# A change to a kernel

A Trainium2 kernel in Tile. Each change is traced through the code before it is run; then its result is given, and at the end why.

## The kernel

This version passes the check below.

~~~python
import math
from contextlib import ExitStack
import numpy as np
import concourse.bass as bass
import concourse.tile as tile
from concourse import mybir
from concourse.masks import make_identity
from concourse._compat import with_exitstack
F32 = mybir.dt.float32
AF = mybir.ActivationFunctionType
ALU = mybir.AluOpType
AX = mybir.AxisListType
PSUM = bass.MemoryType.PSUM
P = 128
EPS = 1e-5
NUM_HEADS = 16
HEAD_DIM = 32
N_GROUP = 4
TOPK_GROUP = 2
TOP_K = 2
def rope_table(seq_len, dim):
    pos = np.arange(seq_len, dtype=np.float32)[:, None]
    div = np.exp(np.arange(0, dim, 2, dtype=np.float32) * np.float32(-math.log(10000.0) / dim))
    angle = (pos * div.astype(np.float32)).astype(np.float64)
    pe = np.zeros((seq_len, dim), dtype=np.float32)
    pe[:, 0::2] = np.sin(angle)
    pe[:, 1::2] = np.cos(angle)
    return np.ascontiguousarray(pe.T)
@with_exitstack
def sandwich_kernel(
    ctx: ExitStack,
    tc: tile.TileContext,
    x: bass.AP,
    w_dkv: bass.AP,
    b_dkv: bass.AP,
    w_dq: bass.AP,
    b_dq: bass.AP,
    w_uk: bass.AP,
    b_uk: bass.AP,
    w_uv: bass.AP,
    b_uv: bass.AP,
    w_uq: bass.AP,
    b_uq: bass.AP,
    w_kr: bass.AP,
    b_kr: bass.AP,
    w_qr: bass.AP,
    b_qr: bass.AP,
    w_o: bass.AP,
    b_o: bass.AP,
    w_router_t: bass.AP,
    e_bias: bass.AP,
    w_up: bass.AP,
    w_down: bass.AP,
    shared_up: bass.AP,
    shared_down: bass.AP,
    pe_t: bass.AP,
    out: bass.AP,
):
    nc = tc.nc
    B, S, D = x.shape
    NE, _, INTER = w_up.shape
    NSH = shared_up.shape[1] // INTER
    NT = S // P
    NK = D // P
    NI = INTER // P
    NPAIR = NUM_HEADS // 2
    PASS = 4
    NTT = PASS * NT
    SCALE = 1.0 / math.sqrt(HEAD_DIM)
    GSZ = NE // N_GROUP
    const = ctx.enter_context(tc.tile_pool(name="const", bufs=1))
    xpool = ctx.enter_context(tc.tile_pool(name="x", bufs=PASS + 1))
    wpool = ctx.enter_context(tc.tile_pool(name="expert", bufs=2))
    small = ctx.enter_context(tc.tile_pool(name="small", bufs=4))
    def load_x(b):
        t = xpool.tile([P, NT, D], F32, tag="x", name=f"x_{b}")
        for i in range(NT):
            nc.sync.dma_start(t[:, i, :], x[b, i * P : (i + 1) * P, :])
        return t
    xs = {0: load_x(0)}
    ident = const.tile([P, P], F32, name="ident")
    make_identity(nc, ident)
    eps_t = const.tile([P, 1], F32, name="eps_t")
    nc.vector.memset(eps_t, EPS)
    def chunked(src, name):
        t = const.tile([P, src.shape[0] // P, src.shape[1]], F32, name=name)
        nc.sync.dma_start(t, src.rearrange("(c p) n -> p c n", p=P))
        return t
    def column(src, name):
        t = const.tile([P, 1], F32, name=name)
        nc.sync.dma_start(t, src.rearrange("(p o) -> p o", o=1))
        return t
    def on_all_partitions(src, name):
        n = src.shape[0]
        t = const.tile([P, n], F32, name=name)
        nc.sync.dma_start(t, src.partition_broadcast(P))
        return t
    def content_weights(w, b, name):
        wt = const.tile([P, NPAIR, 4, HEAD_DIM], F32, name=f"w_{name}")
        nc.vector.memset(wt, 0.0)
        bt = const.tile([P, NPAIR], F32, name=f"b_{name}")
        nc.vector.memset(bt, 0.0)
        wv = w.rearrange("l (p j d) -> l p j d", j=2, d=HEAD_DIM)
        bv = b.rearrange("(p j d) -> j d p", j=2, d=HEAD_DIM)
        for j in range(2):
            nc.sync.dma_start(wt[:, :, 2 * j, :], wv[:, :, j, :])
            with nc.allow_non_contiguous_dma(reason="a bias of 2 KB, once"):
                nc.sync.dma_start(bt[2 * j * HEAD_DIM : (2 * j + 1) * HEAD_DIM, :], bv[j])
        return wt.rearrange("l p s d -> l p (s d)"), bt
    def rope_weights(w, b, name):
        wt = const.tile([P, NK, 4, HEAD_DIM], F32, name=f"w_{name}")
        nc.vector.memset(wt, 0.0)
        bt = const.tile([P, 1], F32, name=f"b_{name}")
        nc.vector.memset(bt, 0.0)
        for s in (1, 3):
            nc.sync.dma_start(wt[:, :, s, :], w.rearrange("(c p) d -> p c d", p=P))
            nc.sync.dma_start(
                bt[s * HEAD_DIM : (s + 1) * HEAD_DIM, :], b.rearrange("(p o) -> p o", o=1)
            )
        return wt.rearrange("l c s d -> l c (s d)"), bt
    wdkv, bdkv = chunked(w_dkv, "wdkv"), column(b_dkv, "bdkv")
    wdq, bdq = chunked(w_dq, "wdq"), column(b_dq, "bdq")
    wkr, bkr = rope_weights(w_kr, b_kr, "kr")
    wqr, bqr = rope_weights(w_qr, b_qr, "qr")
    pe = const.tile([P, S], F32, name="pe")
    nc.vector.memset(pe, 0.0)
    for s in (1, 3):
        nc.sync.dma_start(pe[s * HEAD_DIM : (s + 1) * HEAD_DIM, :], pe_t)
    wuk, buk = content_weights(w_uk, b_uk, "uk")
    wuq, buq = content_weights(w_uq, b_uq, "uq")
    pe_q = const.tile([P, S], F32, name="pe_q")
    nc.vector.tensor_scalar(pe_q, pe, SCALE, None, ALU.mult)
    nc.vector.tensor_scalar(wuq, wuq, SCALE, None, ALU.mult)
    nc.vector.tensor_scalar(buq, buq, SCALE, None, ALU.mult)
    wuv = const.tile([P, D], F32, name="wuv")
    nc.sync.dma_start(wuv, w_uv)
    buv = on_all_partitions(b_uv, "buv")
    wo = chunked(w_o, "wo")
    bo = on_all_partitions(b_o, "bo")
    wr = chunked(w_router_t, "wr")
    ebias = on_all_partitions(e_bias, "ebias")
    tri = const.tile([P, NE, NE], F32, name="tri")
    nc.vector.memset(tri, 0.0)
    for i in range(1, NE):
        nc.vector.memset(tri[:, i, 0:i], 1.0)
    def load_unit(u):
        if u < NSH:
            up = shared_up[:, u * INTER : (u + 1) * INTER]
            down = shared_down[u * INTER : (u + 1) * INTER, :]
        else:
            up, down = w_up[u - NSH], w_down[u - NSH]
        wu = wpool.tile([P, NK, INTER], F32, tag="wu", name=f"wu_{u}")
        wd = wpool.tile([P, NI, D], F32, tag="wd", name=f"wd_{u}")
        nc.sync.dma_start(wu, up.rearrange("(c p) i -> p c i", p=P))
        nc.sync.dma_start(wd, down.rearrange("(c p) d -> p c d", p=P))
        return wu, wd
    def norm_stats(rows, name):
        n = len(rows)
        mv = small.tile([P, n, 2], F32, tag="mv", name=f"mv_{name}")
        for i, r in enumerate(rows):
            st = small.tile([P, 6], F32, tag="st", name=f"st_{name}_{i}")
            nc.vector.bn_stats(st, r)
            nc.vector.bn_aggr(mv[:, i, :], st)
        rstd = small.tile([P, n], F32, tag="rstd", name=f"rstd_{name}")
        nc.scalar.activation(rstd, mv[:, :, 1], AF.Sqrt, bias=eps_t)
        nc.vector.reciprocal(rstd, rstd)
        return mv, rstd
    def normalize(dst, src, mv, rstd, i):
        nc.vector.tensor_scalar(
            dst, src, mv[:, i, 0:1], rstd[:, i : i + 1], ALU.subtract, ALU.mult
        )
    def norm_transposed(xb, pool, psum, dstT, name):
        mv, rstd = norm_stats([xb[:, i, :] for i in range(NT)], name)
        for i in range(NT):
            xn = pool.tile([P, D], F32, tag="xn", name=f"xn_{name}_{i}")
            normalize(xn, xb[:, i, :], mv, rstd, i)
            pt = psum.tile([P, NK, P], F32, tag="t", name=f"pt_{name}_{i}")
            for k in range(NK):
                nc.tensor.transpose(pt[:, k, :], xn[:, k * P : (k + 1) * P], ident)
            nc.scalar.copy(dstT[:, :, i * P : (i + 1) * P], pt)
    def attention(b, pools):
        xb = xs[b]
        sb1, sb2, kqp, pp, cp, ps_s, ps_t, ps_o = pools
        xnT = sb1.tile([P, NK, S], F32, tag="xnT", name=f"xnT_{b}")
        norm_transposed(xb, sb2, ps_t, xnT, f"a{b}")
        def project(w, name):
            ps = ps_o.tile([P, S], F32, tag="o", name=f"ps_{name}_{b}")
            for k in range(NK):
                nc.tensor.matmul(
                    ps, lhsT=w[:, k, :], rhs=xnT[:, k, :], start=(k == 0), stop=(k == NK - 1)
                )
            return ps
        def latent(w, bias, name):
            ps = project(w, name)
            t = sb1.tile([P, S], F32, tag=name, name=f"{name}_{b}")
            nc.scalar.activation(t, ps, AF.Identity, bias=bias)
            return t
        def rope(w, bias, table, name):
            ps = project(w, name)
            t = sb1.tile([P, S], F32, tag=name, name=f"{name}_{b}")
            nc.vector.scalar_tensor_tensor(t, ps, bias, table, ALU.add, ALU.mult)
            return t
        ckv = latent(wdkv, bdkv, "ckv")
        cq = latent(wdq, bdq, "cq")
        kr = rope(wkr, bkr, pe, "kr")
        qr = rope(wqr, bqr, pe_q, "qr")
        v = sb1.tile([P, NT, D], F32, tag="v", name=f"v_{b}")
        for i in range(NT):
            ps = ps_o.tile([P, D], F32, tag="o", name=f"ps_v_{b}_{i}")
            nc.tensor.matmul(ps, lhsT=ckv[:, i * P : (i + 1) * P], rhs=wuv, start=True, stop=True)
            nc.vector.tensor_tensor(v[:, i, :], ps, buv, ALU.add)
        kq = {}
        def pair(p):
            got = []
            for w, bias, c, r, tag in ((wuk, buk, ckv, kr, "k"), (wuq, buq, cq, qr, "q")):
                ps = ps_o.tile([P, S], F32, tag="o", name=f"ps_{tag}_{b}_{p}")
                nc.tensor.matmul(ps, lhsT=w[:, p, :], rhs=c, start=True, stop=True)
                t = kqp.tile([P, S], F32, tag=tag, name=f"{tag}_{b}_{p}")
                nc.vector.scalar_tensor_tensor(t, ps, bias[:, p : p + 1], r, ALU.add, ALU.add)
                got.append(t)
            kq[p] = got
        def scores(p, q2):
            k, q = kq[p]
            tiles = []
            for qt in (2 * q2, 2 * q2 + 1):
                ps = ps_s.tile([P, 2, S], F32, tag="s", name=f"s_{b}_{p}_{qt}")
                for j in range(2):
                    r0 = j * 64
                    nc.tensor.matmul(
                        ps[:, j, :],
                        lhsT=q[r0 : r0 + 64, qt * P : (qt + 1) * P],
                        rhs=k[r0 : r0 + 64, :],
                        start=True,
                        stop=True,
                    )
                tiles.append(ps)
            return tiles
        def softmax(p, q2, tiles):
            got = []
            for qt, ps in zip((2 * q2, 2 * q2 + 1), tiles):
                nmax = small.tile([P, 2], F32, tag="nmax", name=f"nmax_{b}_{p}_{qt}")
                nc.vector.tensor_reduce(nmax, ps, AX.X, ALU.max, negate=True)
                pr = pp.tile([P, 2, S], F32, tag="p", name=f"p_{b}_{p}_{qt}")
                den = small.tile([P, 2], F32, tag="den", name=f"den_{b}_{p}_{qt}")
                for j in range(2):
                    nc.scalar.activation(
                        pr[:, j, :],
                        ps[:, j, :],
                        AF.Exp,
                        bias=nmax[:, j : j + 1],
                        accum_out=den[:, j : j + 1],
                    )
                rden = small.tile([P, 2], F32, tag="rden", name=f"rden_{b}_{p}_{qt}")
                nc.vector.reciprocal(rden, den)
                for j in range(2):
                    nc.gpsimd.tensor_scalar(
                        pr[:, j, :], pr[:, j, :], rden[:, j : j + 1], 1.0, ALU.mult, ALU.mult
                    )
                got.append(pr)
            return got
        def keys_first(p, q2, got):
            if q2 == 0:
                pTs[p] = cp.tile([P, 2, NT, S], F32, tag="pT", name=f"pT_{b}_{p}")
            for qt, pr in zip((2 * q2, 2 * q2 + 1), got):
                for j in range(2):
                    pt = ps_t.tile([P, NT, P], F32, tag="t", name=f"pt_{b}_{p}_{qt}_{j}")
                    for c in range(NT):
                        nc.tensor.transpose(pt[:, c, :], pr[:, j, c * P : (c + 1) * P], ident)
                    to = pTs[p][:, j, :, qt * P : (qt + 1) * P]
                    if j == 0:
                        nc.vector.tensor_copy(to, pt)
                    else:
                        nc.scalar.copy(to, pt)
        def weighted_sum(p, half):
            if p % 2 == 0 and half == 0:
                contexts.append(ps_o.tile([P, S], F32, tag="o", name=f"o_{b}_{p}"))
            o = contexts[-1]
            for c in (2 * half, 2 * half + 1):
                for j in range(2):
                    h = 2 * p + j
                    r0 = (h % 4) * HEAD_DIM
                    nc.tensor.matmul(
                        o[r0 : r0 + HEAD_DIM, :],
                        lhsT=v[:, c, h * HEAD_DIM : (h + 1) * HEAD_DIM],
                        rhs=pTs[p][:, j, c, :],
                        start=(c == 0),
                        stop=(c == NT - 1),
                    )
            if p % 2 == 1 and half == 1:
                t = cp.tile([P, S], F32, tag="ctx", name=f"ctx_{b}_{p}", bufs=NK + 1)
                nc.scalar.copy(t, o)
                contexts[-1] = t
        pTs, contexts, probs = {}, [], {}
        STEPS = 2 * NPAIR
        pair(0)
        pair(1)
        for g in range(STEPS + 3):
            if g < STEPS:
                tiles = scores(g // 2, g % 2)
                probs[g] = softmax(g // 2, g % 2, tiles)
            if g % 2 == 1 and 4 <= g + 1 < STEPS:
                pair((g + 1) // 2)
            if 0 <= g - 3 < STEPS:
                weighted_sum((g - 3) // 2, (g - 3) % 2)
            if 0 <= g - 1 < STEPS:
                keys_first((g - 1) // 2, (g - 1) % 2, probs.pop(g - 1))
        ao = sb1.tile([P, NT, D], F32, tag="ao", name=f"ao_{b}")
        for i in range(NT):
            ps = ps_o.tile([P, D], F32, tag="o", name=f"ps_ao_{b}_{i}")
            for c in range(NK):
                nc.tensor.matmul(
                    ps,
                    lhsT=contexts[c][:, i * P : (i + 1) * P],
                    rhs=wo[:, c, :],
                    start=(c == 0),
                    stop=(c == NK - 1),
                )
            nc.vector.tensor_tensor(ao[:, i, :], ps, bo, ALU.add)
        add_norm(xb, [ao[:, i, :] for i in range(NT)], f"o{b}")
    def add_norm(xb, rows, name):
        mv, rstd = norm_stats(rows, name)
        for i, r in enumerate(rows):
            normalize(r, r, mv, rstd, i)
            nc.gpsimd.tensor_tensor(xb[:, i, :], xb[:, i, :], r, ALU.add)
    def top(values, n, k, per, rp, name):
        shape = [P, per, n, n]
        other = values.unsqueeze(2).to_broadcast(shape)
        this = values.unsqueeze(3).to_broadcast(shape)
        gt = rp.tile(shape, F32, tag=f"gt{n}", name=f"gt_{name}")
        nc.vector.tensor_tensor(gt, other, this, ALU.is_gt)
        eq = rp.tile(shape, F32, tag=f"eq{n}", name=f"eq_{name}")
        nc.vector.tensor_tensor(eq, other, this, ALU.is_equal)
        before = tri[:, 0:n, 0:n].unsqueeze(1).to_broadcast(shape)
        nc.vector.tensor_tensor(eq, eq, before, ALU.mult)
        nc.vector.tensor_tensor(gt, gt, eq, ALU.add)
        chosen = rp.tile([P, per, n], F32, tag=f"chosen{n}", name=f"chosen_{name}")
        nc.vector.tensor_reduce(chosen, gt, AX.X, ALU.add)
        nc.vector.tensor_scalar(chosen, chosen, float(k), None, ALU.is_lt)
        return chosen
    def route(xT, rp, psum, name):
        ps = psum.tile([P, NT, NE], F32, tag="t", name=f"ps_r_{name}")
        for i in range(NT):
            for k in range(NK):
                nc.tensor.matmul(
                    ps[:, i, :],
                    lhsT=xT[:, k, i * P : (i + 1) * P],
                    rhs=wr[:, k, :],
                    start=(k == 0),
                    stop=(k == NK - 1),
                )
        sc = rp.tile([P, NT, NE], F32, tag="sc", name=f"sc_{name}")
        nc.scalar.activation(sc, ps, AF.Sigmoid)
        s = rp.tile([P, NT, NE], F32, tag="s", name=f"s_{name}")
        nc.vector.tensor_tensor(s, sc, ebias.unsqueeze(1).to_broadcast([P, NT, NE]), ALU.add)
        assert GSZ == 4
        sg = s.rearrange("p t (g e) -> p (t g) e", e=GSZ)
        two = rp.tile([P, NT * N_GROUP, 6], F32, tag="two", name=f"two_{name}")
        nc.vector.tensor_tensor(two[:, :, 0:3], sg[:, :, 0:3], sg[:, :, 1:4], ALU.add)
        nc.vector.tensor_tensor(two[:, :, 3:5], sg[:, :, 0:2], sg[:, :, 2:4], ALU.add)
        nc.vector.tensor_tensor(two[:, :, 5:6], sg[:, :, 0:1], sg[:, :, 3:4], ALU.add)
        gs = rp.tile([P, NT, N_GROUP], F32, tag="gs", name=f"gs_{name}")
        nc.vector.tensor_reduce(gs.rearrange("p t g -> p (t g)"), two, AX.X, ALU.max)
        gm = top(gs, N_GROUP, TOPK_GROUP, NT, rp, f"g_{name}")
        gmb = gm.rearrange("p t g -> p (t g)").unsqueeze(2).to_broadcast([P, NT * N_GROUP, GSZ])
        nc.vector.tensor_tensor(sg, sg, gmb, ALU.mult)
        comb = rp.tile([P, NT, NE], F32, tag="comb", name=f"comb_{name}", bufs=PASS)
        nc.vector.tensor_tensor(comb, top(s, NE, TOP_K, NT, rp, f"e_{name}"), sc, ALU.mult)
        total = rp.tile([P, NT], F32, tag="total", name=f"total_{name}")
        nc.vector.tensor_reduce(total, comb, AX.X, ALU.add)
        nc.vector.tensor_scalar(total, total, 1e-20, None, ALU.add)
        nc.vector.reciprocal(total, total)
        nc.vector.tensor_tensor(
            comb, comb, total.unsqueeze(2).to_broadcast([P, NT, NE]), ALU.mult
        )
        return comb
    def ffn(first, units, pools):
        xtp, accp, hp, rp, ps_h, ps_y, ps_t = pools
        xT, comb = [], []
        for g in range(PASS):
            t = xtp.tile([P, NK, S], F32, tag="xT", name=f"xT_{first}_{g}")
            norm_transposed(xs[first + g], hp, ps_t, t, f"f{first + g}")
            xT.append(t)
            comb.append(route(t, rp, ps_t, f"{first + g}"))
        acc = [
            accp.tile([P, NT, D], F32, tag="acc", name=f"acc_{first}_{g}") for g in range(PASS)
        ]
        def hidden(u, g):
            wu = units[u][0]
            hT = hp.tile([P, NI, S], F32, tag="hT", name=f"hT_{first}_{u}_{g}")
            for i in range(NI):
                ps = ps_h.tile([P, S], F32, tag="h", name=f"h_{first}_{u}_{g}_{i}")
                for k in range(NK):
                    nc.tensor.matmul(
                        ps,
                        lhsT=wu[:, k, i * P : (i + 1) * P],
                        rhs=xT[g][:, k, :],
                        start=(k == 0),
                        stop=(k == NK - 1),
                    )
                r = hp.tile([P, S], F32, tag="r", name=f"r_{first}_{u}_{g}_{i}")
                nc.scalar.activation(r, ps, AF.Relu)
                nc.vector.tensor_tensor(hT[:, i, :], r, r, ALU.mult)
            return hT
        def contribute(u, g, hT):
            wd = units[u][1]
            for t in range(NT):
                ps = ps_y.tile([P, D], F32, tag="y", name=f"y_{first}_{u}_{g}_{t}")
                for i in range(NI):
                    nc.tensor.matmul(
                        ps,
                        lhsT=hT[:, i, t * P : (t + 1) * P],
                        rhs=wd[:, i, :],
                        start=(i == 0),
                        stop=(i == NI - 1),
                    )
                a = acc[g][:, t, :]
                if u == 0:
                    nc.vector.tensor_copy(a, ps)
                elif u < NSH:
                    nc.vector.tensor_tensor(a, ps, a, ALU.add)
                else:
                    e = u - NSH
                    nc.vector.scalar_tensor_tensor(
                        a, ps, comb[g][:, t, e : e + 1], a, ALU.mult, ALU.add
                    )
            if u == NSH + NE - 1:
                xb = xs[first + g]
                add_norm(xb, [acc[g][:, t, :] for t in range(NT)], f"y{first + g}")
                for t in range(NT):
                    nc.sync.dma_start(out[first + g, t * P : (t + 1) * P, :], xb[:, t, :])
        waiting = None
        for u in range(NSH + NE):
            for g in range(PASS):
                item = (u, g, hidden(u, g))
                if waiting is not None:
                    contribute(*waiting)
                waiting = item
            if u >= 1 and u + 1 < NSH + NE:
                units[u + 1] = load_unit(u + 1)
        contribute(*waiting)
    for first in range(0, B, PASS):
        units = {}
        with ExitStack() as st:
            def pool(name, bufs, space=None):
                kw = {} if space is None else {"space": space}
                return st.enter_context(tc.tile_pool(name=f"{name}_{first}", bufs=bufs, **kw))
            pools = (
                pool("a_sb1", 1),
                pool("a_sb2", 2),
                pool("a_kq", 3),
                pool("a_p", 4),
                pool("a_c", 2),
                pool("a_ps_s", 2, PSUM),
                pool("a_ps_t", 2, PSUM),
                pool("a_ps_o", 2, PSUM),
            )
            for b in range(first, first + PASS):
                if b not in xs:
                    xs[b] = load_x(b)
                if b + 1 < min(B, first + PASS) and b + 1 not in xs:
                    xs[b + 1] = load_x(b + 1)
                with tc.manual_schedule(engines={mybir.EngineType.PE}):
                    attention(b, pools)
            for u in range(2):
                units[u] = load_unit(u)
        with ExitStack() as st:
            def pool(name, bufs, space=None):
                kw = {} if space is None else {"space": space}
                return st.enter_context(tc.tile_pool(name=f"{name}_{first}", bufs=bufs, **kw))
            pools = (
                pool("f_xT", PASS),
                pool("f_acc", PASS),
                pool("f_h", 2),
                pool("f_r", 2),
                pool("f_ps_h", 3, PSUM),
                pool("f_ps_y", 3, PSUM),
                pool("f_ps_t", 2, PSUM),
            )
            if first + PASS < B:
                xs[first + PASS] = load_x(first + PASS)
            ffn(first, units, pools)
_INS = [
    "L0_attn_x",
    "L0_attn_W_DKV", "L0_attn_b_DKV", "L0_attn_W_DQ", "L0_attn_b_DQ",
    "L0_attn_W_UK", "L0_attn_b_UK", "L0_attn_W_UV", "L0_attn_b_UV",
    "L0_attn_W_UQ", "L0_attn_b_UQ", "L0_attn_W_KR", "L0_attn_b_KR",
    "L0_attn_W_QR", "L0_attn_b_QR", "L0_attn_W_O", "L0_attn_b_O",
    "L0_ffn_router_weight", "L0_ffn_e_bias", "L0_ffn_w_up", "L0_ffn_w_down",
    "L0_ffn_shared_up", "L0_ffn_shared_down",
]
def kernel(**inputs):
    import concourse.bacc as bacc
    from concourse.bass_utils import run_bass_kernel_spmd
    nc = bacc.Bacc("TRN2", target_bir_lowering=False, num_devices=1)
    arrays, args = {}, []
    def give(name, a):
        arrays[name] = np.ascontiguousarray(a)
        args.append(
            nc.dram_tensor(name, a.shape, mybir.dt.from_np(a.dtype), kind="ExternalInput").ap()
        )
    for name in _INS:
        a = np.asarray(inputs[name])
        give(f"in_{name}_dram", a.T if name == "L0_ffn_router_weight" else a)
    shape = tuple(inputs["L0_attn_x"].shape)
    give("pe_dram", rope_table(shape[1], HEAD_DIM))
    args.append(nc.dram_tensor("out_0_dram", shape, F32, kind="ExternalOutput").ap())
    with tile.TileContext(nc) as tc:
        sandwich_kernel(tc, *args)
    r = run_bass_kernel_spmd(nc, [arrays], core_ids=[0])
    return r.results[0]["out_0_dram"]
~~~

## The check

Each version is built for the chip and then run in the instruction-level simulator with its race detector on. The run must end, and the outputs must be finite and agree with the reference within bounds. A version can fail by a data race, a semaphore race, a deadlock, NaN or inf, wrong values, a read of memory that it has not written, or a refusal by the build. The simulator fills memory that was never written with NaN and refuses most reads of bytes that still belong to an earlier tile. Tile gives a tile its slot at its first write; tiles of one tag take their slots in the order in which the code first writes them, while other ready work may be reordered; a deadlock over slots is found when the kernel is built.

## Change 1, to the kernel above

~~~diff
--- before.py
+++ after.py
@@ -64,13 +64,10 @@
     NK = D // P
     NI = INTER // P
     NPAIR = NUM_HEADS // 2
-    PASS = 4
-    NTT = PASS * NT
     SCALE = 1.0 / math.sqrt(HEAD_DIM)
     GSZ = NE // N_GROUP
     const = ctx.enter_context(tc.tile_pool(name="const", bufs=1))
-    xpool = ctx.enter_context(tc.tile_pool(name="x", bufs=PASS + 1))
-    wpool = ctx.enter_context(tc.tile_pool(name="expert", bufs=2))
+    xpool = ctx.enter_context(tc.tile_pool(name="x", bufs=2))
     small = ctx.enter_context(tc.tile_pool(name="small", bufs=4))
     def load_x(b):
         t = xpool.tile([P, NT, D], F32, tag="x", name=f"x_{b}")
@@ -143,17 +140,6 @@
     nc.vector.memset(tri, 0.0)
     for i in range(1, NE):
         nc.vector.memset(tri[:, i, 0:i], 1.0)
-    def load_unit(u):
-        if u < NSH:
-            up = shared_up[:, u * INTER : (u + 1) * INTER]
-            down = shared_down[u * INTER : (u + 1) * INTER, :]
-        else:
-            up, down = w_up[u - NSH], w_down[u - NSH]
-        wu = wpool.tile([P, NK, INTER], F32, tag="wu", name=f"wu_{u}")
-        wd = wpool.tile([P, NI, D], F32, tag="wd", name=f"wd_{u}")
-        nc.sync.dma_start(wu, up.rearrange("(c p) i -> p c i", p=P))
-        nc.sync.dma_start(wd, down.rearrange("(c p) d -> p c d", p=P))
-        return wu, wd
     def norm_stats(rows, name):
         n = len(rows)
         mv = small.tile([P, n, 2], F32, tag="mv", name=f"mv_{name}")
@@ -322,13 +308,14 @@
         for i, r in enumerate(rows):
             normalize(r, r, mv, rstd, i)
             nc.gpsimd.tensor_tensor(xb[:, i, :], xb[:, i, :], r, ALU.add)
-    def top(values, n, k, per, rp, name):
+    def top(values, n, k, per, rp, pp, name):
         shape = [P, per, n, n]
         other = values.unsqueeze(2).to_broadcast(shape)
         this = values.unsqueeze(3).to_broadcast(shape)
-        gt = rp.tile(shape, F32, tag=f"gt{n}", name=f"gt_{name}")
+        mp, tag = (pp, "p") if n == NE else (rp, None)
+        gt = mp.tile(shape, F32, tag=tag or "gt", name=f"gt_{name}")
         nc.vector.tensor_tensor(gt, other, this, ALU.is_gt)
-        eq = rp.tile(shape, F32, tag=f"eq{n}", name=f"eq_{name}")
+        eq = mp.tile(shape, F32, tag=tag or "eq", name=f"eq_{name}")
         nc.vector.tensor_tensor(eq, other, this, ALU.is_equal)
         before = tri[:, 0:n, 0:n].unsqueeze(1).to_broadcast(shape)
         nc.vector.tensor_tensor(eq, eq, before, ALU.mult)
@@ -337,7 +324,7 @@
         nc.vector.tensor_reduce(chosen, gt, AX.X, ALU.add)
         nc.vector.tensor_scalar(chosen, chosen, float(k), None, ALU.is_lt)
         return chosen
-    def route(xT, rp, psum, name):
+    def route(xT, rp, pp, psum, name):
         ps = psum.tile([P, NT, NE], F32, tag="t", name=f"ps_r_{name}")
         for i in range(NT):
             for k in range(NK):
@@ -360,11 +347,12 @@
         nc.vector.tensor_tensor(two[:, :, 5:6], sg[:, :, 0:1], sg[:, :, 3:4], ALU.add)
         gs = rp.tile([P, NT, N_GROUP], F32, tag="gs", name=f"gs_{name}")
         nc.vector.tensor_reduce(gs.rearrange("p t g -> p (t g)"), two, AX.X, ALU.max)
-        gm = top(gs, N_GROUP, TOPK_GROUP, NT, rp, f"g_{name}")
+        gm = top(gs, N_GROUP, TOPK_GROUP, NT, rp, pp, f"g_{name}")
         gmb = gm.rearrange("p t g -> p (t g)").unsqueeze(2).to_broadcast([P, NT * N_GROUP, GSZ])
         nc.vector.tensor_tensor(sg, sg, gmb, ALU.mult)
-        comb = rp.tile([P, NT, NE], F32, tag="comb", name=f"comb_{name}", bufs=PASS)
-        nc.vector.tensor_tensor(comb, top(s, NE, TOP_K, NT, rp, f"e_{name}"), sc, ALU.mult)
+        comb = rp.tile([P, NT, NE], F32, tag="comb", name=f"comb_{name}")
+        chosen = top(s, NE, TOP_K, NT, rp, pp, f"e_{name}")
+        nc.vector.tensor_tensor(comb, chosen, sc, ALU.mult)
         total = rp.tile([P, NT], F32, tag="total", name=f"total_{name}")
         nc.vector.tensor_reduce(total, comb, AX.X, ALU.add)
         nc.vector.tensor_scalar(total, total, 1e-20, None, ALU.add)
@@ -372,113 +360,310 @@
         nc.vector.tensor_tensor(
             comb, comb, total.unsqueeze(2).to_broadcast([P, NT, NE]), ALU.mult
         )
-        return comb
-    def ffn(first, units, pools):
-        xtp, accp, hp, rp, ps_h, ps_y, ps_t = pools
-        xT, comb = [], []
-        for g in range(PASS):
-            t = xtp.tile([P, NK, S], F32, tag="xT", name=f"xT_{first}_{g}")
-            norm_transposed(xs[first + g], hp, ps_t, t, f"f{first + g}")
-            xT.append(t)
-            comb.append(route(t, rp, ps_t, f"{first + g}"))
-        acc = [
-            accp.tile([P, NT, D], F32, tag="acc", name=f"acc_{first}_{g}") for g in range(PASS)
-        ]
-        def hidden(u, g):
-            wu = units[u][0]
-            hT = hp.tile([P, NI, S], F32, tag="hT", name=f"hT_{first}_{u}_{g}")
-            for i in range(NI):
-                ps = ps_h.tile([P, S], F32, tag="h", name=f"h_{first}_{u}_{g}_{i}")
+        return comb, chosen
+    T = B * S
+    REGION = T + P
+    NTILES = (TOP_K * T) // P + NE - 1
+    dram = ctx.enter_context(tc.tile_pool(name="dram", bufs=1, space=bass.MemoryType.DRAM))
+    table = dram.tile([NE * REGION + P, D], F32, name="table")
+    y_rows = dram.tile([NTILES * P, D], F32, name="y_rows")
+    x_rows = dram.tile([T, D], F32, name="x_rows")
+    s_rows = dram.tile([T, D], F32, name="s_rows")
+    keep = ctx.enter_context(tc.tile_pool(name="keep", bufs=1))
+    I32 = mybir.dt.int32
+    slots = [keep.tile([P, NT, TOP_K], I32, name=f"slots_{b}") for b in range(B)]
+    which = keep.tile([P, B * NT, TOP_K, NE], F32, name="which")
+    place = keep.tile([P, B * NT, TOP_K], F32, name="place")
+    weight = keep.tile([P, B * NT, TOP_K], F32, name="weight")
+    counts = [keep.tile([P, NE], F32, name=f"counts_{i}") for i in range(B + 1)]
+    ones = keep.tile([P, P], F32, name="ones")
+    nc.vector.memset(ones, 1.0)
+    nc.vector.memset(counts[0], 0.0)
+    earlier = keep.tile([P, P], F32, name="earlier")
+    nc.gpsimd.memset(earlier, 1.0)
+    nc.gpsimd.affine_select(
+        out=earlier, in_=earlier, pattern=[[1, P]], compare_op=ALU.is_gt, fill=0.0,
+        base=0, channel_multiplier=-1,
+    )
+    eR = keep.tile([P, NE], F32, name="eR")
+    nc.gpsimd.iota(eR, pattern=[[REGION, NE]], base=0, channel_multiplier=0,
+                   allow_small_or_imprecise_dtypes=True)
+    def scatter(dst, idx, src):
+        ins = nc.gpsimd.indirect_dma_start(
+            out=dst,
+            out_offset=bass.IndirectOffsetOnAxis(ap=idx, axis=0),
+            in_=src,
+            in_offset=None,
+        )
+        return ins
+    def assign(b, comb, chosen, xn, rp, psum):
+        cum = rp.tile([P, NT + 1, NE], F32, tag="cum", name=f"cum_{b}")
+        nc.vector.memset(cum[:, 0, :], 0.0)
+        for i in range(NT):
+            nc.vector.tensor_tensor(cum[:, i + 1, :], cum[:, i, :], chosen[:, i, :], ALU.add)
+        ps = psum.tile([P, NT + 1, NE], F32, tag="t", name=f"ps_pos_{b}")
+        nc.tensor.matmul(ps, lhsT=ones, rhs=cum, start=True, stop=False)
+        nc.tensor.matmul(ps[:, 0:NT, :], lhsT=earlier, rhs=chosen, start=False, stop=True)
+        nc.vector.tensor_tensor(counts[b + 1], ps[:, NT, :], counts[b], ALU.add)
+        base = rp.tile([P, NE], F32, tag="base", name=f"base_{b}")
+        nc.vector.tensor_tensor(base, counts[b], eR, ALU.add)
+        slot = rp.tile([P, NT, NE], F32, tag="slot", name=f"slot_{b}")
+        nc.vector.tensor_tensor(
+            slot, ps[:, 0:NT, :], base.unsqueeze(1).to_broadcast([P, NT, NE]), ALU.add
+        )
+        mine = rp.tile([P, NT, NE], F32, tag="mine", name=f"mine_{b}")
+        nc.vector.tensor_tensor(mine, slot, chosen, ALU.mult)
+        pl = place[:, b * NT : (b + 1) * NT, :]
+        total = rp.tile([P, NT], F32, tag="stotal", name=f"stotal_{b}")
+        nc.vector.tensor_reduce(total, mine, AX.X, ALU.add)
+        nc.vector.tensor_reduce(pl[:, :, 1], mine, AX.X, ALU.max)
+        nc.vector.tensor_tensor(pl[:, :, 0], total, pl[:, :, 1], ALU.subtract)
+        nc.vector.tensor_copy(slots[b], pl)
+        for i in range(NT):
+            for j in range(TOP_K):
+                scattered.append(scatter(table[:, :], slots[b][:, i, j : j + 1], xn[:, i, :]))
+        for j in range(TOP_K):
+            wh = which[:, b * NT : (b + 1) * NT, j, :]
+            nc.vector.tensor_tensor(
+                wh, slot, pl[:, :, j].unsqueeze(2).to_broadcast([P, NT, NE]), ALU.is_equal
+            )
+            nc.vector.tensor_tensor(mine, wh, comb, ALU.mult)
+            nc.vector.tensor_reduce(weight[:, b * NT : (b + 1) * NT, j], mine, AX.X, ALU.add)
+    scattered = []
+    def plan(rp):
+        n = counts[B]
+        pads = rp.tile([P, NE], F32, name="pads")
+        nc.vector.tensor_tensor(pads, n, eR, ALU.add)
+        lane = rp.tile([P, 1], F32, name="lane")
+        nc.gpsimd.iota(lane, pattern=[[0, 1]], base=0, channel_multiplier=1,
+                       allow_small_or_imprecise_dtypes=True)
+        zeros = rp.tile([P, D], F32, name="zeros")
+        nc.vector.memset(zeros, 0.0)
+        nc.sync.dma_start(table[NE * REGION :, :], zeros)
+        padi = rp.tile([P, NE], I32, name="padi")
+        nc.vector.tensor_scalar(padi, pads, lane, None, ALU.add)
+        for e in range(NE):
+            scattered.append(scatter(table[:, :], padi[:, e : e + 1], zeros))
+        NQ = T // P
+        steps = rp.tile([P, NTILES + 1], F32, name="steps")
+        nc.gpsimd.iota(steps, pattern=[[1, NTILES + 1]], base=0, channel_multiplier=0,
+                       allow_small_or_imprecise_dtypes=True)
+        full = rp.tile([P, NE], F32, name="full")
+        nc.vector.tensor_scalar(full, n, 1.0 / P, None, ALU.mult)
+        big = rp.tile([P, NE, NQ], F32, name="big_q")
+        nc.vector.tensor_tensor(
+            big,
+            full.unsqueeze(2).to_broadcast([P, NE, NQ]),
+            steps[:, 0:NQ].unsqueeze(1).to_broadcast([P, NE, NQ]),
+            ALU.is_gt,
+        )
+        tiles = rp.tile([P, NE], F32, name="tiles")
+        nc.vector.tensor_reduce(tiles, big, AX.X, ALU.add)
+        ends = rp.tile([P, NE, NE], F32, name="ends")
+        nc.vector.tensor_tensor(
+            ends, tri[:, 0:NE, 0:NE], tiles.unsqueeze(1).to_broadcast([P, NE, NE]), ALU.mult
+        )
+        first = rp.tile([P, NE], F32, name="first")
+        nc.vector.tensor_reduce(first, ends, AX.X, ALU.add)
+        last = rp.tile([P, NE], F32, name="last")
+        nc.vector.tensor_tensor(last, first, tiles, ALU.add)
+        shape = [P, NTILES, NE]
+        at = steps[:, 0:NTILES].unsqueeze(2).to_broadcast(shape)
+        cmp = rp.tile(shape, F32, name="cmp")
+        expert = rp.tile([P, NTILES], F32, name="expert")
+        nc.vector.tensor_tensor(cmp, at, last.unsqueeze(1).to_broadcast(shape), ALU.is_ge)
+        nc.vector.tensor_reduce(expert, cmp, AX.X, ALU.add)
+        begun = rp.tile([P, NTILES], F32, name="begun")
+        nc.vector.tensor_tensor(cmp, at, first.unsqueeze(1).to_broadcast(shape), ALU.is_ge)
+        nc.vector.tensor_tensor(cmp, cmp, first.unsqueeze(1).to_broadcast(shape), ALU.mult)
+        nc.vector.tensor_reduce(begun, cmp, AX.X, ALU.max)
+        row = rp.tile([P, NTILES], F32, name="row")
+        nc.vector.tensor_tensor(row, steps[:, 0:NTILES], begun, ALU.subtract)
+        used = rp.tile([P, NTILES], F32, name="used")
+        nc.vector.tensor_scalar(used, expert, float(NE), float(P), ALU.is_lt, ALU.mult)
+        nc.vector.tensor_tensor(row, row, used, ALU.mult)
+        nc.vector.tensor_scalar(used, expert, float(REGION), None, ALU.mult)
+        lists = rp.tile([P, 2, NTILES], I32, name="lists")
+        nc.vector.tensor_tensor(lists[:, 0, :], row, used, ALU.add)
+        nc.vector.tensor_scalar(lists[:, 1, :], expert, float(NE - 1), None, ALU.min)
+        shift = rp.tile([P, NE], F32, name="shift")
+        nc.vector.scalar_tensor_tensor(shift, first, float(P), eR, ALU.mult, ALU.subtract)
+        shape = [P, B * NT, TOP_K, NE]
+        nc.vector.tensor_tensor(
+            which, which, shift.unsqueeze(1).unsqueeze(1).to_broadcast(shape), ALU.mult
+        )
+        moved = rp.tile([P, B * NT, TOP_K], F32, name="moved")
+        nc.vector.tensor_reduce(moved, which, AX.X, ALU.add)
+        back = keep.tile([P, B * NT, TOP_K], I32, name="back")
+        nc.vector.tensor_tensor(back, moved, place, ALU.add)
+        return lists, back
+    def square(dst, ps, pool, name):
+        r = pool.tile(list(dst.shape), F32, tag="r", name=f"r_{name}")
+        nc.scalar.activation(r, ps, AF.Relu)
+        nc.vector.tensor_tensor(dst, r, r, ALU.mult)
+    def shared(b, xT, hT, finish, hp, psum):
+        NH = NSH * NI
+        for i in range(NH):
+            if i % NI == 0:
+                wsu = hp.tile([P, NK, INTER], F32, tag="wsu", name=f"wsu_{b}_{i}", bufs=2)
+                cols = shared_up[:, i * P : i * P + INTER]
+                nc.sync.dma_start(wsu, cols.rearrange("(c p) i -> p c i", p=P))
+            ps = psum.tile([P, S], F32, tag="o", name=f"h_{b}_{i}")
+            for k in range(NK):
+                nc.tensor.matmul(
+                    ps,
+                    lhsT=wsu[:, k, (i % NI) * P : (i % NI + 1) * P],
+                    rhs=xT[:, k, :],
+                    start=(k == 0),
+                    stop=(k == NK - 1),
+                )
+            square(hT[:, i, :], ps, hp, f"{b}_{i}")
+        for t in range(NT):
+            ps = psum.tile([P, D], F32, tag="o", name=f"y_{b}_{t}")
+            for i in range(NH):
+                nc.tensor.matmul(
+                    ps,
+                    lhsT=hT[:, i, t * P : (t + 1) * P],
+                    rhs=wsd[:, i, :],
+                    start=(i == 0),
+                    stop=(i == NH - 1),
+                )
+            finish(t, ps)
+    def routed(j, row, e, pools):
+        xp, wp, hp, ps_t, ps_h, ps_y = pools
+        xg = xp.tile([P, D], F32, tag="xg", name=f"xg_{j}")
+        nc.sync.dma_start(xg, table[bass.ds(row, P), :])
+        wu = wp.tile([P, NK, INTER], F32, tag="wu", name=f"wu_{j}")
+        wd = wp.tile([P, NI, D], F32, tag="wd", name=f"wd_{j}")
+        nc.sync.dma_start(wu, w_up[bass.ds(e, 1)].rearrange("o (c p) i -> p (o c) i", p=P))
+        nc.sync.dma_start(wd, w_down[bass.ds(e, 1)].rearrange("o (c p) d -> p (o c) d", p=P))
+        pt = ps_t.tile([P, NK, P], F32, tag="t", name=f"pt_g_{j}")
+        for k in range(NK):
+            nc.tensor.transpose(pt[:, k, :], xg[:, k * P : (k + 1) * P], ident)
+        xT = xp.tile([P, NK, P], F32, tag="xT", name=f"xTg_{j}")
+        nc.scalar.copy(xT, pt)
+        ph = ps_h.tile([P, NI, P], F32, tag="h", name=f"hg_{j}")
+        for i in range(NI):
+            for k in range(NK):
+                nc.tensor.matmul(
+                    ph[:, i, :],
+                    lhsT=wu[:, k, i * P : (i + 1) * P],
+                    rhs=xT[:, k, :],
+                    start=(k == 0),
+                    stop=(k == NK - 1),
+                )
+        hT = hp.tile([P, NI, P], F32, tag="hTg", name=f"hTg_{j}")
+        r = hp.tile([P, NI, P], F32, tag="rg", name=f"rg_{j}")
+        nc.scalar.activation(r, ph, AF.Relu)
+        nc.vector.tensor_tensor(hT, r, r, ALU.mult)
+        py = ps_y.tile([P, D], F32, tag="y", name=f"yg_{j}")
+        for i in range(NI):
+            nc.tensor.matmul(
+                py, lhsT=hT[:, i, :], rhs=wd[:, i, :], start=(i == 0), stop=(i == NI - 1)
+            )
+        y = hp.tile([P, D], F32, tag="yg", name=f"ysb_{j}", bufs=3)
+        nc.vector.tensor_copy(y, py)
+        nc.scalar.dma_start(y_rows[j * P : (j + 1) * P, :], y)
+    def combine(b, xb, acc, back, pool):
+        for i in range(NT):
+            c = b * NT + i
+            for j in range(TOP_K):
+                g = pool.tile([P, D], F32, tag="g", name=f"g_{c}_{j}", bufs=4)
+                nc.gpsimd.indirect_dma_start(
+                    out=g,
+                    out_offset=None,
+                    in_=y_rows[:, :],
+                    in_offset=bass.IndirectOffsetOnAxis(ap=back[:, c, j : j + 1], axis=0),
+                )
+                nc.vector.scalar_tensor_tensor(
+                    acc[:, i, :], g, weight[:, c, j : j + 1], acc[:, i, :], ALU.mult, ALU.add
+                )
+        add_norm(xb, [acc[:, i, :] for i in range(NT)], f"y{b}")
+        for i in range(NT):
+            nc.sync.dma_start(out[b, i * P : (i + 1) * P, :], xb[:, i, :])
+    wsd = chunked(shared_down, "wsd")
+    LATE = 1
+    late = {}
+    latep = ctx.enter_context(tc.tile_pool(name="late", bufs=LATE))
+    fh = ctx.enter_context(tc.tile_pool(name="fh", bufs=1))
+    with ExitStack() as st:
+        def pool(name, bufs, space=None):
+            kw = {} if space is None else {"space": space}
+            return st.enter_context(tc.tile_pool(name=name, bufs=bufs, **kw))
+        pools = (
+            pool("a_sb1", 1),
+            pool("a_sb2", 2),
+            pool("a_kq", 2),
+            pool("a_p", 3),
+            pool("a_c", 2),
+            pool("a_ps_s", 2, PSUM),
+            pool("a_ps_t", 2, PSUM),
+            pool("a_ps_o", 2, PSUM),
+        )
+        rp = pool("a_r", 1)
+        for b in range(B):
+            if b not in xs:
+                xs[b] = load_x(b)
+            if b + 1 < B:
+                xs[b + 1] = load_x(b + 1)
+            with tc.manual_schedule(engines={mybir.EngineType.PE}):
+                attention(b, pools)
+            xb = xs.pop(b)
+            for i in range(NT):
+                r0 = b * S + i * P
+                nc.sync.dma_start(x_rows[r0 : r0 + P, :], xb[:, i, :])
+            wait = b >= B - LATE
+            xT = (latep if wait else pools[0]).tile(
+                [P, NK, S], F32, tag="fT" if wait else "xnT", name=f"xT_{b}")
+            xn = pools[0].tile([P, NT, D], F32, tag="ao", name=f"xn_{b}")
+            mv, rstd = norm_stats([xb[:, i, :] for i in range(NT)], f"f{b}")
+            for i in range(NT):
+                normalize(xn[:, i, :], xb[:, i, :], mv, rstd, i)
+                pt = pools[6].tile([P, NK, P], F32, tag="t", name=f"pt_f{b}_{i}")
                 for k in range(NK):
-                    nc.tensor.matmul(
-                        ps,
-                        lhsT=wu[:, k, i * P : (i + 1) * P],
-                        rhs=xT[g][:, k, :],
-                        start=(k == 0),
-                        stop=(k == NK - 1),
-                    )
-                r = hp.tile([P, S], F32, tag="r", name=f"r_{first}_{u}_{g}_{i}")
-                nc.scalar.activation(r, ps, AF.Relu)
-                nc.vector.tensor_tensor(hT[:, i, :], r, r, ALU.mult)
-            return hT
-        def contribute(u, g, hT):
-            wd = units[u][1]
-            for t in range(NT):
-                ps = ps_y.tile([P, D], F32, tag="y", name=f"y_{first}_{u}_{g}_{t}")
-                for i in range(NI):
-                    nc.tensor.matmul(
-                        ps,
-                        lhsT=hT[:, i, t * P : (t + 1) * P],
-                        rhs=wd[:, i, :],
-                        start=(i == 0),
-                        stop=(i == NI - 1),
-                    )
-                a = acc[g][:, t, :]
-                if u == 0:
-                    nc.vector.tensor_copy(a, ps)
-                elif u < NSH:
-                    nc.vector.tensor_tensor(a, ps, a, ALU.add)
-                else:
-                    e = u - NSH
-                    nc.vector.scalar_tensor_tensor(
-                        a, ps, comb[g][:, t, e : e + 1], a, ALU.mult, ALU.add
-                    )
-            if u == NSH + NE - 1:
-                xb = xs[first + g]
-                add_norm(xb, [acc[g][:, t, :] for t in range(NT)], f"y{first + g}")
-                for t in range(NT):
-                    nc.sync.dma_start(out[first + g, t * P : (t + 1) * P, :], xb[:, t, :])
-        waiting = None
-        for u in range(NSH + NE):
-            for g in range(PASS):
-                item = (u, g, hidden(u, g))
-                if waiting is not None:
-                    contribute(*waiting)
-                waiting = item
-            if u >= 1 and u + 1 < NSH + NE:
-                units[u + 1] = load_unit(u + 1)
-        contribute(*waiting)
-    for first in range(0, B, PASS):
-        units = {}
-        with ExitStack() as st:
-            def pool(name, bufs, space=None):
-                kw = {} if space is None else {"space": space}
-                return st.enter_context(tc.tile_pool(name=f"{name}_{first}", bufs=bufs, **kw))
-            pools = (
-                pool("a_sb1", 1),
-                pool("a_sb2", 2),
-                pool("a_kq", 3),
-                pool("a_p", 4),
-                pool("a_c", 2),
-                pool("a_ps_s", 2, PSUM),
-                pool("a_ps_t", 2, PSUM),
-                pool("a_ps_o", 2, PSUM),
-            )
-            for b in range(first, first + PASS):
-                if b not in xs:
-                    xs[b] = load_x(b)
-                if b + 1 < min(B, first + PASS) and b + 1 not in xs:
-                    xs[b + 1] = load_x(b + 1)
-                with tc.manual_schedule(engines={mybir.EngineType.PE}):
-                    attention(b, pools)
-            for u in range(2):
-                units[u] = load_unit(u)
-        with ExitStack() as st:
-            def pool(name, bufs, space=None):
-                kw = {} if space is None else {"space": space}
-                return st.enter_context(tc.tile_pool(name=f"{name}_{first}", bufs=bufs, **kw))
-            pools = (
-                pool("f_xT", PASS),
-                pool("f_acc", PASS),
-                pool("f_h", 2),
-                pool("f_r", 2),
-                pool("f_ps_h", 3, PSUM),
-                pool("f_ps_y", 3, PSUM),
-                pool("f_ps_t", 2, PSUM),
-            )
-            if first + PASS < B:
-                xs[first + PASS] = load_x(first + PASS)
-            ffn(first, units, pools)
+                    nc.tensor.transpose(pt[:, k, :], xn[:, i, k * P : (k + 1) * P], ident)
+                nc.scalar.copy(xT[:, :, i * P : (i + 1) * P], pt)
+            comb, chosen = route(xT, rp, pools[3], pools[6], f"{b}")
+            assign(b, comb, chosen, xn, rp, pools[6])
+            if wait:
+                late[b] = xT
+            else:
+                def finish(t, ps):
+                    y = pools[1].tile([P, D], F32, tag="ysh", name=f"ysh_{b}_{t}")
+                    nc.scalar.copy(y, ps)
+                    nc.sync.dma_start(s_rows[b * S + t * P : b * S + (t + 1) * P, :], y)
+                hT = pools[4].tile([P, NSH * NI, S], F32, tag="pT", name=f"hT_{b}")
+                shared(b, xT, hT, finish, fh, pools[7])
+    with ExitStack() as st:
+        def pool(name, bufs, space=None):
+            kw = {} if space is None else {"space": space}
+            return st.enter_context(tc.tile_pool(name=name, bufs=bufs, **kw))
+        rp = pool("p_r", 1)
+        xp, wp, hp = pool("g_x", 3), pool("g_w", 2), pool("g_h", 2)
+        cp = pool("c", 2)
+        ps_t, ps_h, ps_y = pool("g_ps_t", 2, PSUM), pool("g_ps_h", 2, PSUM), pool("g_ps_y", 2, PSUM)
+        ps_o = pool("g_ps_o", 2, PSUM)
+        lists, back = plan(rp)
+        with tc.manual_schedule(engines={mybir.EngineType.SP}):
+            for j in range(NTILES):
+                row = nc.sync.value_load(lists[0:1, 0, j : j + 1], min_val=0, max_val=NE * REGION)
+                e = nc.sync.value_load(lists[0:1, 1, j : j + 1], min_val=0, max_val=NE - 1)
+                routed(j, row, e, (xp, wp, hp, ps_t, ps_h, ps_y))
+        for b in range(B - LATE, B):
+            acc = cp.tile([P, NT, D], F32, tag="acc", name=f"acc_{b}", bufs=3)
+            hT = cp.tile([P, NSH * NI, S], F32, tag="hT", name=f"hT_{b}", bufs=1)
+            shared(b, late[b], hT, lambda t, ps: nc.scalar.copy(acc[:, t, :], ps), fh, ps_o)
+            late[b] = acc
+        for b in range(B):
+            xb = xpool.tile([P, NT, D], F32, tag="x", name=f"x2_{b}")
+            acc = late[b] if b in late else cp.tile(
+                [P, NT, D], F32, tag="acc", name=f"acc2_{b}", bufs=3)
+            for i in range(NT):
+                r0 = b * S + i * P
+                nc.sync.dma_start(xb[:, i, :], x_rows[r0 : r0 + P, :])
+                if b not in late:
+                    nc.sync.dma_start(acc[:, i, :], s_rows[r0 : r0 + P, :])
+            combine(b, xb, acc, back, cp)
 _INS = [
     "L0_attn_x",
     "L0_attn_W_DKV", "L0_attn_b_DKV", "L0_attn_W_DQ", "L0_attn_b_DQ",
~~~

### Trace

1. Hunks in order.
- `PASS`, `NTT`, `wpool` go; `xpool` drops to `bufs=2` (tag "x").
- `load_unit` goes.
- `top` puts the NE-wide `gt` and `eq` in `pp` under tag "p"; the group-wide ones go to `rp` under "gt" and "eq".
- `route` takes `pp`, drops `bufs=PASS` on "comb", and returns `chosen`.
- `ffn` is replaced by DRAM tiles `table`, `y_rows`, `x_rows`, `s_rows`, the pool `keep`, and `scatter`, `assign`, `plan`, `shared`, `routed`, `combine`.
- First phase: `a_kq` 3→2, `a_p` 4→3, tags "xnT", "ao", "pT", "t", "o" reused. Second phase: four PSUM pools of 2, `value_load` on SP.

2. Shapes. NUM_HEADS × HEAD_DIM gives D = 512, NK = 4. `weighted_sum` covers c = 0..3 with `stop=(c == NT - 1)`, so NT = 4, S = 512. `GSZ == 4` gives NE = 16. B, INTER and NSH are not printed; B is a multiple of 4.

3. Slots in attention. Can `a_kq` = 2 deadlock? `pair(2)` is written at g = 3, after `scores(1, 1)`; the readers of pair 0 ended at g = 1, so its slot is free. Tag "p" with 3 slots: softmax(0) takes two. Softmax(1) takes the third for qt = 2 and needs a fourth for qt = 3, freed by `keys_first(0)`. That call needs PE transposes, which follow `scores(1)` in PE order. `scores(1)` needs both "s" slots, freed by softmax(0), which has its "p" slots. The j = 1 copies `nc.scalar.copy(to, pt)` share ScalarE with the waiting Exp, but only PE is under `manual_schedule`, so ready copies can go ahead. At g = 2, `scores(2)` needs the slot of g = 1, qt = 3, whose Exp needs `keys_first(0)`, already earlier in PE order. No cycle. `xpool` = 2: x_{b+1} takes the slot of x_{b-1}, released after the `x_rows` store and `normalize`.

4. Reused tags. `gt` and `eq` are 4×16×16×4 = 4 KiB, equal to `pr` (2×512×4), two live of three. `xn` on "ao" is written after `add_norm` finishes with `ao`; `xT` on "xnT" after the last `project`. PSUM phase one: 4 + 2 + 2 = 8 banks. Phase two: "t" 1 bank ×2, "y" ×2, "o" ×2, and "h" of NI×512 bytes, one bank if NI ≤ 4, giving 8.

5. SBUF, phase one, per partition. Constants about 52.5 KiB without `wsd`; x 16; `a_sb1` 32; `a_sb2` 8; `a_kq` 8; "p" 12; "pT" 32; "ctx" 10; `late` 8; "r" 2; `keep` and `a_r` about 8: about 189 KiB. With INTER = 256, NSH = 2, `wsd` and "wsu" add 8 + 8, about 205 KiB against roughly 208 (the Trainium skill, "SBUF — State Buffer"). The byte total cannot be formed without INTER, NSH and B; the margin may be thin.

6. `assign`, positions. `ones` × `cum` with `start=True` writes 80 columns of one bank; `earlier` × `chosen` adds onto the first 64, whose bits are set. `affine_select` keeps free − partition > 0, so `earlier[k, m]` is 1 for k < m, and the sum counts earlier tokens. `ps[:, NT, :]` is the batch total. A slot is at most e×REGION + T − 1, so slots of different experts differ. For experts a < b, `max` gives b's slot and `total − max` gives a's, also when a's slot is 0. `is_equal` matches only the chosen expert, because an unchosen slot lies in its own region (at most T < REGION). Indices are unique within each scatter.

7. `plan`. Pad rows are e×REGION + n + lane ≤ e×REGION + T + 127, inside the region and disjoint from token rows. `tiles` = ⌈n/128⌉; the sum is at most 2T/128 + 15 = NTILES. Take n = (130, 0, 100, …): tiles (2, 0, 1), first (0, 2, 2), last (2, 2, 3). Tile 2 counts two `last` ≤ 2, expert 2, `begun` = 2, row 2×REGION. Tile 1 reads rows 128..255: two tokens, then pad rows 130..255. An unused tile has expert 16, `used` = 0, row NE×REGION, the block zeroed by `nc.sync.dma_start(table[NE * REGION :, :], zeros)`. `back` = place + first×128 − eR is the token's row in `y_rows`. `which` is filled for all b and j before it is scaled.

8. Scatters into `table`. `scatter` passes `out=table[:, :]` with an `IndirectOffsetOnAxis`, which names the whole tile, so Tile records each scatter as a write of `table`, and orders it against the others, the zero DMA and the later `table[bass.ds(row, P), :]` reads. The list `scattered` is filled and never consumed, so no ordering rests on it.

9. Does anything see the unwritten rows? `table` has 16×(T+128)+128 rows; 2T + 16×128 + 128 are written. The rest stay NaN in the simulator. The direct reads in `routed` touch written rows only (step 7). The scatters name the whole, partly NaN tile as an operand; the Trainium skill does not say whether that view is checked. In `combine` the gather names `y_rows[:, :]`, and `routed` stores rows j×128.. for every j < NTILES, so that source is wholly written.

10. Register loads. `value_load` reads `lists` on partition 0, int32, written by VectorE from whole fp32 numbers below 2^24. Each trip holds two SP registers, `row` used by one DMA and `e` by two; `manual_schedule` on SP keeps load, load, DMA, DMA, DMA in order, so lifetimes end within the trip. The `y_rows` store goes from ScalarE, so SP waits only on "xg", "wu", "wd" slots, freed by PE. Bounds: row + 128 ≤ table rows, e ≤ 15.

11. Operands. `nc.vector.tensor_tensor(slot, ps…, base…)` has one PSUM input. GpSimd touches `earlier`, `eR`, `lane`, `steps`, all SBUF. The broadcast `shift` against `which` is four-dimensional, partition from dim 0. Indirect DMAs issue from GpSimd, as the Trainium skill, "DMA: Bandwidth & Descriptors", requires.

12. `shared` and the tail. `wsu` for i = 0 holds columns 0..INTER−1, for i = NI the next unit; `wsd[:, i, :]` matches chunk i. `finish` runs inside its own trip, so `b` is current. `s_rows` is written for b < B−1 and read only `if b not in late`. "acc" has 3 slots: acc_{B−1} is held to the end, and acc2_0, acc2_1, … rotate through the other two from the free pool. `late[B-1]` lives in `latep`, opened outside both phases.

13. Weighing. No printed line gives a certain fault: indices, slot counts, banks and writers-before-readers all close. Open risks: SBUF space in phase one (step 5), a build refusal of one of the new instruction forms, then the whole-tile view of the partly unwritten `table` (step 9). The riskiest new access is `table[bass.ds(row, P), :]`; it is closed by `scatter(table[:, :], padi[:, e : e + 1], zeros)` and the zero DMA. The forecast is a pass, with modest confidence.

Verdict before the run: it passes the check (chance of passing: 50 in 100).

### Result

The version passed the check. It also gave the right result on a Trainium2 chip.

## Why change 1 passed

A near version produced NaN or inf:

~~~text
NonfiniteError: table_155 has 65536 nan elements, 100%
~~~

From that version to this one:

~~~diff
--- before.py
+++ after.py
@@ -440,4 +440,5 @@
         zeros = rp.tile([P, D], F32, name="zeros")
         nc.vector.memset(zeros, 0.0)
+        nc.sync.dma_start(table[NE * REGION :, :], zeros)
         padi = rp.tile([P, NE], I32, name="padi")
         nc.vector.tensor_scalar(padi, pads, lane, None, ALU.add)
~~~

The weak point is the load `nc.sync.dma_start(xg, table[bass.ds(row, P), :])`, which runs for all `NTILES` tiles, a worst-case count. For a tile past the last `last`, `expert` is NE, `used` is 0 and `row` becomes NE×REGION. No scatter reaches that block: token and pad rows end at e×REGION + T + 127, inside each region. Its one writer is `nc.sync.dma_start(table[NE * REGION :, :], zeros)` in `plan`. Partly filled tiles are covered by the `padi` scatters.

The deciding rule comes from the check and the message: unwritten memory holds NaN, and a load of such DRAM rows as float32 stops the run. The near version lacks the zero DMA. Its message counts 65536 NaN elements of `table_155`, 100%: 128 rows × 512 columns, one whole block. A used tile holds at least one token row, so it could not be 100% NaN. The message names no instruction; the reader is likely the `xg` load of an unused tile.

By the code, `back` points only at token rows of used tiles, so on a chip the stale block would likely not reach `out` (not run). This version's correctness on the chip comes from its own chip run.

The trace in hindsight. Step 7 decided it: an unused tile reads row NE×REGION, which the zero DMA writes.

Step 5, "Constants about 52.5 KiB": they add to about 36 KiB, so its totals of 189 and 205 KiB become about 172 and 188, and "may be thin" does not follow for its guessed INTER = 256, NSH = 2. Step 10, "SP waits only on" the slots: SP also waits for `lists` and for the writes to `table`.

Step 8's whole-tile dependency and step 10's register lifetimes rested on unprinted builder behaviour. The result settles the space, the new instruction forms, and step 9's doubt: scatters naming the partly unwritten `table` were accepted.

To carry over. When a loop of worst-case length reads DRAM rows at an offset computed at run time, work out the offset for the unused trips and the tail of partly filled tiles, and find the line that writes those rows before the read.
